# A change to a kernel

A Trainium2 kernel in Tile. Each change is traced through the code before it is run; then its result is given, and at the end why.

## The kernel

This version passes the check below. Parts that the changes do not touch are left out, as marked.

~~~python
import math
from contextlib import ExitStack
import concourse.bass as bass
import concourse.tile as tile
from concourse import mybir
from concourse._compat import with_exitstack
from concourse.masks import make_identity
F32 = mybir.dt.float32
F32R = mybir.dt.float32r
AF = mybir.ActivationFunctionType
ALU = mybir.AluOpType
AX = mybir.AxisListType
P = 128
HD = 16
HP = 32
KS = 4 * HD
HG = 4
EPS_LN = 1e-5
EPS = 1e-6
Q_B = 128.0
ROPE_BASE = 10000.0
TWO_PI_HI = 6.28125
TWO_PI_LO = 2.0 * math.pi - 6.28125
ROUND = 1.5 * 2.0**23
SIN_MAX = 3.1415925
@with_exitstack
def xattn_ffn(
# ... lines 28 to 33 left out
    wkv: bass.AP,
    wout: bass.AP,
    bout: bass.AP,
# ... lines 37 to 39 left out
):
    nc = tc.nc
    B, S, D = x.shape
    C = ctxT.shape[1]
    F = wfcT.shape[1]
    NT = S // P
    NTT = B * NT
    KD, KC, KF = D // P, C // P, F // P
    NH = D // HD
    NG = NH // HG
    NS = 4
    NU = NT * HG // 2
    LEAD = 12
# ... lines 53 to 58 stand in the diff
    big = ctx.enter_context(tc.tile_pool(name="big", bufs=1))
    small = ctx.enter_context(tc.tile_pool(name="small", bufs=4))
    dram = ctx.enter_context(tc.tile_pool(name="dram", bufs=1, space=bass.MemoryType.DRAM))
    x_sb = big.tile([P, NTT, D], F32, name="x_sb")
    wq_sb = big.tile([P, KD, D], F32, name="wq_sb", tag="w0")
    wkv_sb = big.tile([P, KC, 2 * D], F32, name="wkv_sb", tag="w1")
    wout_sb = big.tile([P, KD, D], F32, name="wout_sb")
    bout_sb = const.tile([P, D], F32, name="bout_sb")
    wfc_d = dram.tile([D, F], F32, name="wfc_d")
    wproj_d = dram.tile([F, D], F32, name="wproj_d")
    q_st, k_st = {}, {}
    q_d = [dram.tile([4 * D, S], F32, name=f"q_d{b}") for b in range(B)]
# ... lines 71 to 77 stand in the diff
    ps_v = attn.enter_context(tc.tile_pool(name="ps_v", bufs=1, space=PSUM))
    ps_t = attn.enter_context(tc.tile_pool(name="ps_t", bufs=1, space=PSUM))
    ordered = {
        mybir.EngineType.PE,
        mybir.EngineType.DVE,
# ... lines 83 to 87 left out
    def load_x(b, t0=0, n=NT):
        nc.sync.dma_start(
            x_sb[:, b * NT + t0 : b * NT + t0 + n, :],
            x[b, t0 * P : (t0 + n) * P, :].rearrange("(t p) d -> p t d", p=P),
        )
    ctx_tiles = {}
    def load_ctx(b):
        ctx_tiles[b] = apool.tile([P, KC, S], F32, name=f"c_sb{b}", tag="c_sb", bufs=1)
# ... lines 96 to 152 stand in the diff
        va_i = big.tile([P, NT, VW], F32, name=f"va{i}", tag=f"va{i}")
        nc.gpsimd.memset(va_i, 1.0)
        va.append(va_i)
    def rstd(var, scale, eps, n, name):
        r = small.tile([P, n], F32, name=name, tag=f"rstd{n}")
        nc.gpsimd.tensor_scalar(r, var, scale, eps, ALU.mult, ALU.add)
# ... lines 159 to 198 stand in the diff
            norms[b] = [small.tile([P, NT, 2], F32, name=f"mv1_{b}", tag="mv1")]
        mv = norms[b][0]
        st = small.tile([P, 6], F32, name=f"st1_{b}_{t}", tag="st1")
        nc.vector.bn_stats(st, x_sb[:, b * NT + t, :])
        nc.vector.bn_aggr(mv[:, t, :], st)
        if t == NT - 1:
            norms[b].append(rstd(mv[:, :, 1], 1.0, EPS_LN, NT, f"r1_{b}"))
    xh, xT = {}, {}
# ... lines 207 to 281 stand in the diff
        for n, st, d in (("k", k_st, k_d), ("q", q_st, q_d)):
            st[i] = big.tile([P, 2, S], F32R, name=f"{n}_st{i}", tag=f"{n}_st{i % NS}")
            nc.sync.dma_start(
                st[i].bitcast(F32),
                d[b][r0 : r0 + HG * KS, :].rearrange("(r p) s -> p r s", p=P),
            )
    half_rows = [slice(h * KS, (h + 1) * KS) for h in range(2)]
    mx = {}
    mrows = {}
    def logits(i, u):
        t, r = divmod(u, 2)
        lp = ps_s.tile([P, 2, S], F32, name=f"lp{i}_{u}", tag="s")
        for h, rows in enumerate(half_rows):
            nc.tensor.matmul(
                lp[:, h, :],
                q_st[i][rows, r, t * P : (t + 1) * P],
                k_st[i][rows, r, :],
                start=True,
                stop=True,
            )
        return lp
    def maxima(i, u, lp):
        t, r = divmod(u, 2)
        if u == 0:
            mx[i] = small.tile([P, NT, 2, 2], F32, name=f"mx{i}", tag="mx")
        nc.vector.tensor_reduce(mx[i][:, t, :, r], lp, AX.X, ALU.max, negate=True)
        if u == NU - 1:
            mp = mparts[i % 2].rearrange("p t (h c) -> p t h c", h=2)
            high = mp[:, :, :, 0:2]
            nc.vector.tensor_copy(high.bitcast(F32R), mx[i])
# ... lines 312 to 325 stand in the diff
        for h, rows in enumerate(half_rows):
            nc.tensor.matmul(
                sp[:, h, :],
                k_st[i][rows, r, c * P : (c + 1) * P],
                q_st[i][rows, r, :],
# ... lines 331 to 333 left out
        for h, rows in enumerate(half_rows):
            nc.tensor.matmul(
                sp[:, h, :], sel[rows, r, :], mrows[i][rows, :], start=False, stop=True
            )
        es = apool.tile([P, 2, S], F32, name=f"es{i}_{u}", tag="es", bufs=NES)
        nc.scalar.activation(es, sp, AF.Exp, scale=1.0 / math.sqrt(HD))
        return es
    def weigh(i, c, es, av):
        b, g = divmod(i, NG)
        for r in range(2):
            for h in range(2):
                j = 2 * r + h
                v0 = (g * HG + j) * VS
                nc.tensor.matmul(
                    av[j * HP : (j + 1) * HP, :],
                    va[b % 2][:, c, v0 : v0 + HP],
                    es[r][:, h, :],
                    start=c == 0,
# ... lines 352 to 358 stand in the diff
        nc.scalar.copy(avs, av)
        nc.sync.dma_start(av_d[b][g * P : (g + 1) * P, :], avs)
        if g == 0:
            aT[b] = big.tile([P, KD, S], F32, name=f"aT{b}", tag="aT", bufs=2)
        if g % 2 == 0:
            return
        rows = av_d[b][n * 2 * P : (n + 1) * 2 * P, :].rearrange("(h r) s -> h r s", r=HP)
        W = 2 * HG * S // P
        den = small.tile([P, W], F32, name=f"den{i}", tag="den", bufs=2)
        rec = rden_d[b][n * 2 * HG : (n + 1) * 2 * HG, :]
        def fetch():
            nc.sync.dma_start(den, rows[:, HD, :].rearrange("h (q w) -> h q w", w=W))
            nc.sync.dma_start(aT[b][:, n, :], rows[:, 0:HD, :])
        def invert():
            nc.vector.reciprocal(den, den)
            nc.sync.dma_start(rec.rearrange("h (q w) -> (h q) w", w=W), den)
        def spread():
# ... lines 376 to 395 stand in the diff
    gam_pr = const.tile([P, 3], F32, name="gam_pr")
    def chunk(c):
        if c < NW:
            k, n = divmod(c, FB)
            rows, cols = slice(k * P, (k + 1) * P), slice(n * 512, (n + 1) * 512)
# ... lines 401 to 416 stand in the diff
        low = apool.tile([P, D], F32, name=f"low{c}", tag="low", bufs=1)
# ... lines 418 to 436 stand in the diff
            f = len(wproj_sb)
            w = big.tile([P, 2, D], F32R, name=f"wproj{f}", tag=f"{n}_st{i % NS}")
            nc.sync.dma_start(
                w.bitcast(F32),
                wproj_d[f * P : (f + 2) * P, :].rearrange("(k p) n -> p k n", p=P),
            )
            for k in range(2):
                wproj_sb[f + k] = w[:, k, :]
    mv1, f1, dT = {}, {}, {}
    def stats(i):
        st = small.tile([P, 6], F32, name=f"st2_{i}", tag="st2")
        mv1[i] = small.tile([P, 2], F32, name=f"mv2_{i}", tag="mv2")
# ... lines 449 to 612 stand in the diff
    ps_h = ctx.enter_context(tc.tile_pool(name="ps_h", bufs=2, space=PSUM))
    ps_o = ctx.enter_context(tc.tile_pool(name="ps_o", bufs=1, space=PSUM))
    ps_x = ctx.enter_context(tc.tile_pool(name="ps_x", bufs=1, space=PSUM))
    ps_m = ctx.enter_context(tc.tile_pool(name="ps_m", bufs=1, space=PSUM))
    ones_r = fpool.tile([P, P], F32R, name="ones_r", bufs=1)
    wsum = fpool.tile([P, D], F32, name="wsum", bufs=1)
    hid, parts, acc, fin, outs, opre = {}, {}, {}, {}, {}, {}
    def xbank(name):
        return ps_x.tile([P, KD, P], F32, name=name, tag="x")
    def first(b, f):
        hp = ps_h.tile([P, S], F32, name=f"hp{b}_{f}", tag="h")
        for k in range(KD):
            for half in range(2):
                nc.tensor.matmul(
                    hp,
                    wfc_sb[k][:, f * P : (f + 1) * P],
                    dT[b][half][:, k, :],
                    start=half == 0 and k == 0,
                    stop=half == 1 and k == KD - 1,
# ... lines 632 to 634 left out
    def split(b, f):
        x = hid.pop((b, f))
        high = fpool.tile([P, S], F32R, name=f"hh{b}_{f}", tag="hh", bufs=UB)
        nc.scalar.copy(high, x)
        low = fpool.tile([P, S], F32R, name=f"hl{b}_{f}", tag="hl", bufs=UB)
        if f == 0:
            acc[b] = [
                fpool.tile([P, S], F32, name=f"acc{n}{b}", tag=f"acc{n}") for n in range(2)
            ]
            nc.scalar.activation(acc[b][1], x, AF.Square)
            nc.vector.tensor_tensor(low, x, high.bitcast(F32), ALU.subtract)
            acc[b].append(x)
        else:
            sq = fpool.tile([P, S], F32, name=f"sq{b}_{f}", tag="sq")
            nc.scalar.activation(sq, x, AF.Square)
            old = acc[b].pop() if f == 1 else acc[b][0]
            nc.vector.tensor_tensor(acc[b][0], old, x, ALU.add)
            nc.vector.tensor_tensor(low, x, high.bitcast(F32), ALU.subtract)
            nc.vector.tensor_tensor(acc[b][1], acc[b][1], sq, ALU.add)
        parts[b, f] = (high, low)
# ... lines 655 to 659 left out
        for half in range(2):
# ... lines 661 to 692 left out
    def centered(b, t):
        o = fpool.tile([P, D], F32, name=f"o{b}_{t}", tag="o", bufs=4)
        nc.vector.scalar_tensor_tensor(
            o, wsum, fin[b][0][:, 0, t : t + 1], outs[b][t], ALU.mult, ALU.add
        )
        opre[b, t] = o
    def finish(b, t):
        o = opre.pop((b, t))
        nc.vector.scalar_tensor_tensor(
            o, o, fin[b][1][:, t : t + 1], x_sb[:, b * NT + t, :], ALU.mult, ALU.add
# ... lines 703 to 705 left out
    with tc.manual_schedule(engines=ordered):
        gam4 = small.tile([P, NT], F32, name="gam4", tag="gam4")
        nc.gpsimd.tensor_scalar(gam4, ones[:, 0:NT], gam_pr[:, 0:1], None, ALU.mult)
        steps = [(b, f) for b in range(B) for f in range(KF)]
        todo = list(steps)
        after = {}
        ds = {}
        hold = 0
# ... lines 714 to 720 stand in the diff
                b, f = steps[n]
                first(b, f)
                split(b, f)
                if f == KF - 1 and b + 1 < B:
# ... lines 725 to 731 stand in the diff
                    i = (b + 1) * NT + t
                    if f == at[t] - 4:
                        stats(i)
# ... lines 735 to 741 stand in the diff
                column_sums()
            count = 0
            while todo and count < 2 and n >= hold:
                sb, sf = todo[0]
                m = sb * KF + sf
                if on and n - m < 2:
                    break
                if sb == B - 1 and sf >= KF - 2:
                    break
                todo.pop(0)
                count += 1
                for t in range(NT):
                    second(sb, sf, t)
                if sf == KF - 1:
                    hold = n + 3
                    for t in range(NT):
                        behind(n, lambda b=sb, t=t: centered(b, t))
                        behind(n + 1 + t, lambda b=sb, t=t: finish(b, t))
# ... lines 760 to 786 left out
):
# ... lines 788 to 790 left out
    D = np.shape(x)[-1]
# ... lines 792 to 795 left out
    wkv = np.asarray(L0_xattn_Wkv)
# ... lines 797 to 809 left out
    args = [
        nc.dram_tensor(k, a.shape, mybir.dt.from_np(a.dtype), kind="ExternalInput").ap()
        for k, a in arrays.items()
    ]
    args.append(nc.dram_tensor("out", np.shape(x), F32, kind="ExternalOutput").ap())
# ... lines 815 to 818 left out
~~~

## The check

Each version is built for the chip and then run in the instruction-level simulator with its race detector on. The run must end, and the outputs must be finite and agree with the reference within bounds. A version can fail by a data race, a semaphore race, a deadlock, NaN or inf, wrong values, a read of memory that it has not written, or a refusal by the build. The simulator fills memory that was never written with NaN and refuses most reads of bytes that still belong to an earlier tile. Tile gives a tile its slot at its first write; tiles of one tag take their slots in the order in which the code first writes them, while other ready work may be reordered; a deadlock over slots is found when the kernel is built.

## Change 1, to the kernel above

~~~diff
--- before.py
+++ after.py
@@ -53,6 +53,8 @@
     NES = 4
     VS = HD + 1
     FB = F // 512
+    XH = 3
+    RATE, RATE_END = 1.3, 1.1
     UB = 5
     PSUM = bass.MemoryType.PSUM
     const = ctx.enter_context(tc.tile_pool(name="const", bufs=1))
@@ -71,7 +73,7 @@
     k_d = [dram.tile([4 * D, S], F32, name=f"k_d{b}") for b in range(B)]
     av_d = [dram.tile([NG * P, S], F32, name=f"av_d{b}") for b in range(B)]
     rden_d = [dram.tile([NH, S], F32, name=f"rden_d{b}") for b in range(B)]
-    trig_d = [dram.tile([P, 2, S], F32, name=f"trig_d{b}") for b in range(B)]
+    trig_d = dram.tile([2, 2, HD // 2, B * S], F32, name="trig_d")
     attn = ExitStack()
     apool = attn.enter_context(tc.tile_pool(name="apool", bufs=2))
     ps_s = attn.enter_context(tc.tile_pool(name="ps_s", bufs=3, space=PSUM))
@@ -96,57 +98,56 @@
         nc.sync.dma_start(ctx_tiles[b], ctxT[b].rearrange("(k p) s -> p k s", p=P))
     def load_columns(dst, w, c0, c1):
         nc.sync.dma_start(dst[:, :, c0:c1], w[:, c0:c1].rearrange("(k p) n -> p k n", p=P))
-    def load_pos(b):
-        p = apool.tile([P, S], F32, name=f"pos{b}", tag="wch", bufs=3)
-        nc.sync.dma_start(
-            p, pos[:, b * S : (b + 1) * S].unsqueeze(0).to_broadcast([P // 2, 2, S])
-        )
-        return p
-    posb = [load_pos(0)]
-    load_x(0, 0, 2)
-    load_x(0, 2, 2)
+    TW = B * S // HD * 2
+    trig_sb = apool.tile([P, 4, TW], F32, name="trig_sb", tag="es", bufs=NES)
+    pos_sb = trig_sb[:, 0, :]
+    load_x(0, 0, 1)
+    for n in range(2):
+        nc.scalar.dma_start(
+            pos_sb[n * P // 2 : (n + 1) * P // 2, :],
+            pos.rearrange("a (c w) -> a c w", w=TW)
+            .unsqueeze(0)
+            .to_broadcast([4, 2, B * S // TW, TW]),
+        )
+    for t in range(1, NT):
+        load_x(0, t, 1)
+    ctx_tiles[0] = apool.tile([P, KC, S], F32, name="c_sb0", tag="c_sb", bufs=1)
+    nc.scalar.dma_start(ctx_tiles[0], ctxT[0].rearrange("(k p) s -> p k s", p=P))
+    load_columns(wkv_sb, wkv, 0, P)
     load_columns(wq_sb, wq, 0, P)
-    load_ctx(0)
-    load_columns(wkv_sb, wkv, 0, P)
-    load_columns(wq_sb, wq, P, D)
-    load_columns(wkv_sb, wkv, P, 2 * D)
-    nc.sync.dma_start(bout_sb, bout.to_broadcast([P, D]))
     ident = const.tile([P, P], F32, name="ident")
     make_identity(nc, ident)
     ones = const.tile([P, P], F32, name="ones")
     nc.gpsimd.memset(ones, 1.0)
     mhalf = const.tile([P, NT], F32, name="mhalf")
     nc.gpsimd.memset(mhalf, -0.5)
+    row = apool.tile([P, P], F32, name="row", tag="avs")
+    r4 = row.rearrange("p (n i c) -> p n i c", n=2, i=4)
+    for i in range(4):
+        nc.gpsimd.memset(r4[:, :, i, :], ROPE_BASE ** (-i / 4.0))
     col = const.tile([P, 2], F32, name="col")
-    for n in range(2):
-        row = apool.tile([P, P], F32, name=f"row{n}", tag="avs")
-        if n == 0:
-            r3 = row.rearrange("p (h i a) -> p h i a", i=4, a=2)
-            for i in range(4):
-                nc.gpsimd.memset(r3[:, :, i, :], ROPE_BASE ** (-i / 4.0))
-        else:
-            r3 = row.rearrange("p (h j r) -> p h j r", j=2, r=HD // 2)
-            for j in range(2):
-                nc.gpsimd.memset(r3[:, :, j, :], 2.0 * j - 1.0)
-        nc.vector.tensor_tensor(row, row, ident, ALU.mult)
-        nc.vector.tensor_reduce(col[:, n : n + 1], row, AX.X, ALU.add)
+    nc.gpsimd.memset(col[0 : P // 2, 1:2], math.pi / 2)
+    nc.gpsimd.memset(col[P // 2 : P, 1:2], 0.0)
+    nc.vector.tensor_tensor(row, row, ident, ALU.mult)
+    nc.vector.tensor_reduce(col[:, 0:1], row, AX.X, ALU.add)
     mparts = []
     for i in range(2):
         mp = apool.tile([P, NT, P], F32, name=f"mparts{i}", tag=f"mparts{i}", bufs=1)
         nc.gpsimd.memset(mp, 0.0)
         mparts.append(mp)
     sel_col = const.tile([P, 2], F32, name="sel_col")
-    nc.vector.tensor_reduce(
-        sel_col,
-        ident.rearrange("p (h c) -> p h c", h=2)[:, :, 0:4].rearrange(
-            "p h (l r) -> p r h l", r=2
-        ),
-        AX.XY,
-        ALU.add,
-    )
     sel = const.tile([P, 2, P], F32R, name="sel")
-    for r in range(2):
-        nc.vector.tensor_scalar(sel[:, r, :], ones, sel_col[:, r : r + 1], None, ALU.mult)
+    def make_sel():
+        nc.vector.tensor_reduce(
+            sel_col,
+            ident.rearrange("p (h c) -> p h c", h=2)[:, :, 0:4].rearrange(
+                "p h (l r) -> p r h l", r=2
+            ),
+            AX.XY,
+            ALU.add,
+        )
+        for r in range(2):
+            nc.vector.tensor_scalar(sel[:, r, :], ones, sel_col[:, r : r + 1], None, ALU.mult)
     VW = NH * VS + HD
     va = []
     for i in range(2):
@@ -159,40 +160,43 @@
         nc.gpsimd.tensor_tensor(r, r, mhalf[:, :n], ALU.pow)
         return r
     trig = big.tile([P, 2, 2, S], F32, name="trig", tag="w5")
-    def trig_table(b, pb, e):
-        ang = apool.tile([P, 2, S], F32, name=f"ang{b}", tag="es", bufs=NES)
-        e.tensor_scalar(ang[:, 0, :], pb, col[:, 0:1], math.pi / 2, ALU.mult, ALU.add)
-        e.tensor_scalar(ang[:, 1, :], pb, col[:, 0:1], col[:, 1:2], ALU.mult, ALU.mult)
+    def trig_tables():
+        ang, turns, sines = (trig_sb[:, n, :] for n in range(1, 4))
+        e = nc.vector
+        e.tensor_scalar(ang, pos_sb, col[:, 0:1], col[:, 1:2], ALU.mult, ALU.add)
+        e.tensor_scalar(turns, ang, 0.5 / math.pi, ROUND, ALU.mult, ALU.add)
+        e.tensor_scalar(turns, turns, ROUND, None, ALU.subtract)
+        for part in (TWO_PI_HI, TWO_PI_LO):
+            e.scalar_tensor_tensor(ang, turns, -part, ang, ALU.mult, ALU.add)
+        e.tensor_scalar(ang, ang, SIN_MAX, -SIN_MAX, ALU.min, ALU.max)
+        half = P // 2
+        nc.scalar.activation(sines, ang, AF.Sin)
+        nc.scalar.activation(turns[half:, :], ang[half:, :], AF.Sin, scale=-1.0)
+        for n, j, src in ((0, 0, sines), (0, 1, sines), (1, 0, turns), (1, 1, sines)):
+            nc.sync.dma_start(
+                trig_d[n, j].rearrange("r (c w) -> (r c) w", w=TW),
+                src[n * half : (n + 1) * half, :],
+            )
+    def load_trig(b):
         for n in range(2):
-            a = ang[:, n, :]
-            turns = apool.tile([P, S], F32, name=f"turns{b}_{n}", tag="avs")
-            e.tensor_scalar(turns, a, 0.5 / math.pi, ROUND, ALU.mult, ALU.add)
-            e.tensor_scalar(turns, turns, ROUND, None, ALU.subtract)
-            for part in (TWO_PI_HI, TWO_PI_LO):
-                if e is nc.vector:
-                    e.scalar_tensor_tensor(a, turns, -part, a, ALU.mult, ALU.add)
-                else:
-                    turn = apool.tile([P, S], F32, name=f"turn{b}_{n}_{part}", tag="low", bufs=1)
-                    e.tensor_scalar(turn, turns, part, None, ALU.mult)
-                    e.tensor_tensor(a, a, turn, ALU.subtract)
-            e.tensor_scalar(a, a, SIN_MAX, -SIN_MAX, ALU.min, ALU.max)
-        return ang
-    def trig_sin(b, ang):
-        if b == 0:
-            nc.scalar.activation(trig[:, 0, :, :], ang, AF.Sin)
-        else:
-            nc.scalar.activation(ang, ang, AF.Sin)
-            nc.sync.dma_start(trig_d[b], ang)
-    def load_trig(b):
-        nc.sync.dma_start(trig[:, b % 2, :, :], trig_d[b])
-    prologue = [True]
-    later = {}
-    def put_off(s, f):
-        later.setdefault(s, []).append(f)
+            nc.sync.dma_start(
+                trig[:, b % 2, n, :],
+                trig_d[n]
+                .rearrange("j r t -> (j r) t")[:, b * S : (b + 1) * S]
+                .unsqueeze(0)
+                .to_broadcast([P // HD, HD, S]),
+            )
+    later = {}, {}
+    def put_off(k, f, end=0):
+        later[end].setdefault(k, []).append(f)
+    def run(k, end=0):
+        for f in later[end].pop(k, []):
+            f()
     def bank(name):
         if prologue[0]:
             return ps_s.tile([P, 2, S], F32, name=name, tag="s")[:, 0, :]
         return ps_t.tile([P, S], F32, name=name, tag="t")
+    prologue = [True]
     norms = {}
     def norm1(b, t):
         if t == 0:
@@ -207,75 +211,107 @@
     def normed(b, t):
         tt = b * NT + t
         mv, r = norms[b]
-        xh[b, t] = apool.tile([P, D], F32, name=f"xh{tt}", tag="xh")
+        xh[b, t] = apool.tile([P, D], F32, name=f"xh{tt}", tag="xh", bufs=XH)
         nc.vector.tensor_scalar(
             xh[b, t], x_sb[:, tt, :], mv[:, t, 0:1], r[:, t : t + 1], ALU.subtract, ALU.mult
         )
-        nc.gpsimd.tensor_tensor(x_sb[:, tt, :], x_sb[:, tt, :], bout_sb, ALU.add)
-    def tokens(b, t, s):
-        if t == 0:
-            xT[b] = big.tile([P, KD, S], F32, name=f"xT{b}", tag="w4")
-        tp = bank(f"xtp{b}_{t}")
-        for k in range(KD):
-            nc.tensor.transpose(
-                tp[:, k * P : (k + 1) * P], xh[b, t][:, k * P : (k + 1) * P], ident
-            )
-        put_off(
-            s + 1,
-            lambda: nc.scalar.copy(
-                xT[b][:, :, t * P : (t + 1) * P], tp.rearrange("p (k n) -> p k n", k=KD)
-            ),
-        )
+    def add_bias(b, t):
+        nc.gpsimd.tensor_tensor(
+            x_sb[:, b * NT + t, :], x_sb[:, b * NT + t, :], bout_sb, ALU.add
+        )
+    def product(p, w, x, start, stop):
+        for j in range(P // HP):
+            nc.tensor.matmul(
+                p[j * HP : (j + 1) * HP, :],
+                w[:, j * HP : (j + 1) * HP],
+                x,
+                start=start,
+                stop=stop,
+            )
+    class Chore:
+        def __init__(self, name, steps, step, post, cost=1.0, ready=0):
+            self.name, self.steps, self.step, self.post = name, steps, step, post
+            self.cost, self.ready, self.done = cost, ready, 0
+        def go(self):
+            if self.done == 0:
+                self.p = bank(self.name)
+            self.step(self.p, self.done)
+            self.done += 1
+            return self.done == self.steps
+    def tokens(b, t, ready=0):
+        def step(tp, _):
+            if t == 0:
+                xT[b] = big.tile([P, KD, S], F32, name=f"xT{b}", tag="w4")
+            for k in range(KD):
+                nc.tensor.transpose(
+                    tp[:, k * P : (k + 1) * P], xh[b, t][:, k * P : (k + 1) * P], ident
+                )
+        def post(tp, k):
+            put_off(
+                k + 1,
+                lambda: nc.scalar.copy(
+                    xT[b][:, :, t * P : (t + 1) * P], tp.rearrange("p (k n) -> p k n", k=KD)
+                ),
+            )
+            if b > 0 and t + XH < NT:
+                put_off(k + 1, lambda: normed(b, t + XH), 1)
+        return Chore(f"xtp{b}_{t}", 1, step, post, 0.7, ready)
     SWAP = [(p // HD) * HD + (p + HD // 2) % HD for p in range(32)]
-    def heads(b, n, what, s):
+    def heads(b, n, what):
         name = f"{what}{b}_{n}"
-        p = bank(f"{what}p{b}_{n}")
-        src, w, kk = (xT[b], wq_sb, KD) if what == "q" else (ctx_tiles[b], wkv_sb, KC)
-        for k in range(kk):
-            nc.tensor.matmul(
-                p, w[:, k, n * P : (n + 1) * P], src[:, k, :], start=k == 0, stop=k == kk - 1
-            )
-        e = nc.vector if prologue[0] else nc.gpsimd
-        rot = apool.tile([P, S], F32, name=f"rot_{name}", tag="rot")
-        oth = apool.tile([P, S], F32, name=f"oth_{name}", tag="oth")
-        high = apool.tile([P, S], F32R, name=f"sh_{name}", tag="sh")
-        low = apool.tile([P, S], F32, name=f"sl_{name}", tag="sl")
-        dst = (q_d if what == "q" else k_d)[b][n * 4 * P : (n + 1) * 4 * P, :]
-        rows = dst.rearrange("(p k) s -> k p s", k=4)
-        def turn():
-            nc.scalar.copy(rot, p)
-            nc.vector.stream_shuffle(oth, p, SWAP)
-            e.tensor_tensor(oth, oth, trig[:, b % 2, 1, :], ALU.mult)
-            e.tensor_tensor(rot, rot, trig[:, b % 2, 0, :], ALU.mult)
-            e.tensor_tensor(rot, rot, oth, ALU.add)
-        def split():
-            nc.scalar.copy(high, rot)
-            e.tensor_tensor(low, rot, high.bitcast(F32), ALU.subtract)
-        def store(part, blocks):
-            for i in blocks:
-                nc.sync.dma_start(rows[i], part)
-        hs, ls = ((0, 2), (1, 3)) if what == "q" else ((0, 1), (2, 3))
-        put_off(s + 1, turn)
-        put_off(s + 4, split)
-        put_off(s + 5, lambda: store(high.bitcast(F32), hs))
-        put_off(s + 6, lambda: store(low, ls))
-    def values(b, t, s):
-        p = bank(f"vp{b}_{t}")
-        for k in range(KC):
-            nc.tensor.matmul(
+        steps = KD if what == "q" else KC
+        def step(p, k):
+            src, w = (xT[b], wq_sb) if what == "q" else (ctx_tiles[b], wkv_sb)
+            product(p, w[:, k, n * P : (n + 1) * P], src[:, k, :], k == 0, k == steps - 1)
+        def post(p, k):
+            e = nc.vector if prologue[0] else nc.gpsimd
+            rot = apool.tile([P, S], F32, name=f"rot_{name}", tag="rot")
+            oth = apool.tile([P, S], F32, name=f"oth_{name}", tag="oth")
+            high = apool.tile([P, S], F32R, name=f"sh_{name}", tag="sh")
+            low = apool.tile([P, S], F32, name=f"sl_{name}", tag="sl")
+            dst = (q_d if what == "q" else k_d)[b][n * 4 * P : (n + 1) * 4 * P, :]
+            rows = dst.rearrange("(p k) s -> k p s", k=4)
+            def swap():
+                nc.vector.stream_shuffle(oth, rot, SWAP)
+                e.tensor_tensor(oth, oth, trig[:, b % 2, 1, :], ALU.mult)
+                e.tensor_tensor(rot, rot, trig[:, b % 2, 0, :], ALU.mult)
+                e.tensor_tensor(rot, rot, oth, ALU.add)
+                if not prologue[0]:
+                    e.tensor_copy(high, rot)
+                    e.tensor_tensor(low, rot, high.bitcast(F32), ALU.subtract)
+            def split():
+                nc.scalar.copy(high, rot)
+                e.tensor_tensor(low, rot, high.bitcast(F32), ALU.subtract)
+            def store(part, blocks):
+                for i in blocks:
+                    nc.sync.dma_start(rows[i], part)
+            hs, ls = ((0, 2), (1, 3)) if what == "q" else ((0, 1), (2, 3))
+            put_off(k + 1, lambda: nc.scalar.copy(rot, p))
+            put_off(k + 1, swap, 1)
+            if prologue[0]:
+                put_off(k + 1, split, 1)
+            d = 1 if prologue[0] else 4
+            put_off(k + d, lambda: store(high.bitcast(F32), hs), 1)
+            put_off(k + d + (not prologue[0]), lambda: store(low, ls), 1)
+        return Chore(f"{what}p{name}", steps, step, post)
+    def values(b, t):
+        def step(p, k):
+            product(
                 p,
                 ctx_tiles[b][:, k, t * P : (t + 1) * P],
                 wkv_sb[:, k, D : 2 * D],
-                start=k == 0,
-                stop=k == KC - 1,
-            )
-        put_off(
-            s + 1,
-            lambda: nc.scalar.copy(
-                va[b % 2][:, t, 0 : NH * VS].rearrange("p (h d) -> p h d", d=VS)[:, :, 0:HD],
-                p.rearrange("p (h d) -> p h d", d=HD),
-            ),
-        )
+                k == 0,
+                k == KC - 1,
+            )
+        def post(p, k):
+            put_off(
+                k + 1,
+                lambda: nc.scalar.copy(
+                    va[b % 2][:, t, 0 : NH * VS].rearrange("p (h d) -> p h d", d=VS)[:, :, 0:HD],
+                    p.rearrange("p (h d) -> p h d", d=HD),
+                ),
+            )
+        return Chore(f"vp{b}_{t}", KC, step, post)
     def load_stacks(i):
         b, g = divmod(i, NG)
         r0 = g * HG * KS
@@ -312,14 +348,14 @@
             nc.vector.tensor_tensor(
                 mp[:, :, :, 2:4].bitcast(F32R), mx[i], high, ALU.subtract
             )
-    def place_maxima(i, s):
-        tp = bank(f"mtp{i}")
-        for t in range(NT):
-            nc.tensor.transpose(tp[:, t * P : (t + 1) * P], mparts[i % 2][:, t, :], ident)
-        def post():
+    def place_maxima(i):
+        def step(tp, _):
+            for t in range(NT):
+                nc.tensor.transpose(tp[:, t * P : (t + 1) * P], mparts[i % 2][:, t, :], ident)
+        def post(tp, k):
             mrows[i] = apool.tile([P, S], F32R, name=f"mrows{i}", tag="mrows")
-            nc.scalar.copy(mrows[i], tp)
-        put_off(s + 1, post)
+            put_off(k + 1, lambda: nc.scalar.copy(mrows[i], tp))
+        return Chore(f"mtp{i}", 1, step, post, 0.7)
     def exponentials(i, u):
         c, r = divmod(u, 2)
         sp = ps_s.tile([P, 2, S], F32, name=f"sp{i}_{u}", tag="s")
@@ -352,7 +388,7 @@
                     stop=c == NT - 1,
                 )
     aT = {}
-    def attended(i, av, s):
+    def attended(i, av, k):
         b, g = divmod(i, NG)
         n = g // 2
         avs = apool.tile([P, S], F32, name=f"avs{i}", tag="avs")
@@ -376,20 +412,24 @@
             rb = big.tile([P, S], F32, name=f"rb{i}", tag="rb")
             nc.sync.dma_start(rb, rec.unsqueeze(1).to_broadcast([2 * HG, HD, S]))
             nc.gpsimd.tensor_tensor(aT[b][:, n, :], aT[b][:, n, :], rb, ALU.mult)
-        put_off(s + 2, fetch)
-        put_off(s + 5, invert)
-        put_off(s + 7, spread)
-    def projected(b, t, p):
-        for k in range(KD):
-            nc.tensor.matmul(
+        put_off(k + 2, fetch, 1)
+        put_off(k + 6, invert, 1)
+        put_off(k + 7, spread, 1)
+    def projected(b, t, ready=0):
+        def step(p, k):
+            product(
                 p,
                 aT[b][:, k, t * P : (t + 1) * P],
                 wout_sb[:, k, :],
-                start=k == 0,
-                stop=k == KD - 1,
+                k == 0,
+                k == KD - 1,
             )
         tt = b * NT + t
-        return lambda: nc.vector.tensor_tensor(x_sb[:, tt, :], p, x_sb[:, tt, :], ALU.add)
+        def post(p, k):
+            put_off(
+                k + 1, lambda: nc.vector.tensor_tensor(x_sb[:, tt, :], p, x_sb[:, tt, :], ALU.add)
+            )
+        return Chore(f"op{b}_{t}", KD, step, post, 1.0, ready)
     NW = F // P
     wsums = const.tile([P, 2 * NW], F32, name="wsums")
     gam_fc = const.tile([P, 3], F32, name="gam_fc")
@@ -401,16 +441,17 @@
             return wfcT[rows, cols], wfc_d[rows, cols], gam_fc
         rows = slice((c - NW) * P, (c - NW + 1) * P)
         return wprojT[rows, :], wproj_d[rows, :], gam_pr
-    def sum_chunk(c, s):
+    def sum_chunk(c, k):
         w = apool.tile([P, D], F32, name=f"wm{c}", tag="wch", bufs=3)
         nc.sync.dma_start(w, chunk(c)[0])
         put_off(
-            s + 6,
+            k + 4,
             lambda: nc.vector.tensor_reduce(
                 wsums[:, c : c + 1], w, AX.X, ALU.add, apply_absolute_value=True
             ),
-        )
-    def sign_chunk(c, s):
+            1,
+        )
+    def sign_chunk(c, k):
         w = apool.tile([P, D], F32, name=f"ws{c}", tag="wch", bufs=3)
         src, dst, gam = chunk(c)
         nc.sync.dma_start(w, src)
@@ -418,19 +459,21 @@
         nc.gpsimd.tensor_scalar(low, w, gam[:, 2:3], None, ALU.is_lt)
         nc.gpsimd.tensor_scalar(w, w, gam[:, 1:2], None, ALU.is_gt)
         nc.gpsimd.tensor_tensor(w, w, low, ALU.subtract)
-        put_off(s + 6, lambda: nc.sync.dma_start(dst, w))
-    def mean_abs(layer, gam, s):
+        put_off(k + 4, lambda: nc.sync.dma_start(dst, w), 1)
+    def mean_abs(layer, gam):
         total = small.tile([P, 1], F32, name=f"total{layer}", tag="total")
         nc.vector.tensor_reduce(
             total, wsums[:, layer * NW : (layer + 1) * NW], AX.X, ALU.add
         )
-        gp = bank(f"gp{layer}")
-        nc.tensor.matmul(gp[:, 0:1], ones, total, start=True, stop=True)
-        def post():
-            nc.vector.tensor_scalar(gam[:, 0:1], gp[:, 0:1], 1.0 / (F * D), None, ALU.mult)
-            nc.vector.tensor_scalar(gam[:, 1:2], gam[:, 0:1], EPS, 0.5, ALU.add, ALU.mult)
-            nc.vector.tensor_scalar(gam[:, 2:3], gam[:, 1:2], -1.0, None, ALU.mult)
-        put_off(s + 1, post)
+        def step(gp, _):
+            nc.tensor.matmul(gp[:, 0:1], ones, total, start=True, stop=True)
+        def post(gp, k):
+            def f():
+                nc.vector.tensor_scalar(gam[:, 0:1], gp[:, 0:1], 1.0 / (F * D), None, ALU.mult)
+                nc.vector.tensor_scalar(gam[:, 1:2], gam[:, 0:1], EPS, 0.5, ALU.add, ALU.mult)
+                nc.vector.tensor_scalar(gam[:, 2:3], gam[:, 1:2], -1.0, None, ALU.mult)
+            put_off(k + 1, f)
+        return Chore(f"gp{layer}", 1, step, post, 0.3)
     wproj_sb = {}
     def load_second(i):
         for n in "kq":
@@ -449,164 +492,232 @@
         nc.vector.bn_stats(st, x_sb[:, i, :])
         nc.vector.bn_aggr(mv1[i], st)
         f1[i] = rstd(mv1[i][:, 1:2], 1.0 + EPS, EPS * EPS_LN, 1, f"r_a{i}")
-    def prepare(i, pool, tag):
-        d = pool.tile([P, D], F32, name=f"d{i}", tag=tag)
+    def prepare(i, pool, tag, bufs=2):
+        d = pool.tile([P, D], F32, name=f"d{i}", tag=tag, bufs=bufs)
         nc.vector.tensor_scalar(
             d, x_sb[:, i, :], mv1[i][:, 0:1], f1[i], ALU.subtract, ALU.mult
         )
         return d
-    def first_T(i, d, bank):
+    def first_T(i, d, tp):
         b, t = divmod(i, NT)
         if t == 0:
             dT[b] = (
                 big.tile([P, KD, S], F32R, name=f"dTh{b}", tag="aT", bufs=2),
                 big.tile([P, KD, S], F32R, name=f"dTl{b}", tag=f"va{b % 2}"),
             )
-        tp = bank(f"tp_d{i}")
         for k in range(KD):
             nc.tensor.transpose(tp[:, k, :], d[:, k * P : (k + 1) * P], ident)
-        high, low = (x[:, :, t * P : (t + 1) * P] for x in dT[b])
-        nc.scalar.copy(high, tp)
-        nc.vector.tensor_tensor(low, tp, high.bitcast(F32), ALU.subtract)
+        def split():
+            high, low = (x[:, :, t * P : (t + 1) * P] for x in dT[b])
+            nc.scalar.copy(high, tp)
+            nc.vector.tensor_tensor(low, tp, high.bitcast(F32), ALU.subtract)
+        return split
+    def first_chore(t, ready):
+        split = []
+        def step(p, _):
+            split.append(first_T(t, first_d.pop(t), p.rearrange("p (k n) -> p k n", k=KD)))
+        return Chore(f"tp_d{t}", 1, step, lambda p, k: put_off(k + 1, split[0]), 0.7, ready)
     n_groups = B * NG
-    def run(s):
-        for f in later.pop(s, []):
-            f()
+    n_units = n_groups * NU
+    k0 = -1000
+    def chore(c):
+        nonlocal k0
+        while not c.go():
+            pass
+        c.post(c.p, k0)
+        k0 += 1
+        run(k0)
+        run(k0, 1)
+    trig_tables()
     for t in range(NT):
         norm1(0, t)
-    for b in range(1, B):
-        posb.append(load_pos(b))
-    trig_sin(0, trig_table(0, posb[0], nc.vector))
-    normed(0, 0)
-    normed(0, 1)
-    s0 = -1000
-    steps = [
-        lambda s: heads(0, 0, "k", s),
-        lambda s: tokens(0, 0, s),
-        lambda s: tokens(0, 1, s),
-        lambda s: tokens(0, 2, s),
-        lambda s: tokens(0, 3, s),
-        None,
-        lambda s: heads(0, 0, "q", s),
-        lambda s: values(0, 0, s),
-        lambda s: values(0, 1, s),
-        lambda s: heads(0, 1, "k", s),
-        lambda s: values(0, 2, s),
-        lambda s: values(0, 3, s),
-        lambda s: heads(0, 1, "q", s),
-    ]
-    for n, step in enumerate(steps):
-        run(s0)
-        if step:
-            step(s0)
-        if n in (1, 2):
-            normed(0, n + 1)
-        s0 += 1
-    angs = [trig_table(b, posb[b], nc.vector if b < 3 else nc.gpsimd) for b in range(1, B)]
-    for n in range(4):
-        run(s0)
-        s0 += 1
+    load_trig(0)
+    load_columns(wkv_sb, wkv, D, 2 * D)
+    load_columns(wkv_sb, wkv, P, D)
+    load_columns(wq_sb, wq, P, D)
+    for t in range(XH):
+        normed(0, t)
+    prologue[0] = False
+    first_keys = heads(0, 0, "k")
+    while not first_keys.go():
+        pass
+    prologue[0] = True
+    for t in range(NT):
+        chore(tokens(0, t))
+        if t + XH < NT:
+            normed(0, t + XH)
+    first_keys.post(first_keys.p, k0)
+    chore(heads(0, 0, "q"))
     load_stacks(0)
+    make_sel()
     load_x(1)
-    for n in range(4):
-        run(s0)
-        s0 += 1
-    assert not later
-    for i in range(1, 4):
-        load_stacks(i)
-    nc.sync.dma_start(wout_sb, wout.rearrange("(k p) n -> p k n", p=P))
+    nc.sync.dma_start(bout_sb, bout.to_broadcast([P, D]))
+    for t in range(NT):
+        chore(values(0, t))
+    prologue[0] = False
     lps = {}
+    fill = [heads(0, 1, "k"), heads(0, 1, "q")]
     for n in range(LEAD + 2):
+        k0 += 1
+        if n == 8:
+            load_stacks(1)
+        run(k0)
         if n < LEAD:
             lps[n] = logits(*divmod(n, NU))
         if n > 0 and n - 1 < LEAD:
             maxima(*divmod(n - 1, NU), lps.pop(n - 1))
-        if n == NU + 1:
-            place_maxima(0, 0)
-            run(1)
-    for b in range(1, B):
-        trig_sin(b, angs[b - 1])
-    prologue[0] = False
-    av, es = {}, {}
-    for s in range(n_groups * NU + 3):
-        i, u = divmod(s, NU)
-        b, g = divmod(i, NG)
-        on = i < n_groups
-        run(s)
-        if u == 2 and i > 0:
-            attended(i - 1, av.pop(i - 1), s)
-        if on:
-            if u == 3 and 4 <= i + 3 < n_groups:
+        run(k0, 1)
+        if fill and n < LEAD - 2:
+            if fill[0].go():
+                fill[0].post(fill[0].p, k0)
+                fill.pop(0)
+        if n == LEAD:
+            c = place_maxima(0)
+            c.go()
+            c.post(c.p, k0)
+    assert not fill
+    nc.sync.dma_start(wout_sb, wout.rearrange("(k p) n -> p k n", p=P))
+    k0 += 1
+    for d in later:
+        for k in sorted(d):
+            d.setdefault(max(k - k0, 0), []).extend(d.pop(k))
+    stream = []
+    for s in range(n_units):
+        stream.append(("s", s))
+        if s + LEAD < n_units:
+            stream.append(("l", s + LEAD))
+    bursts = [stream[j : j + 3] for j in range(0, len(stream), 3)]
+    burst_of = {x: k for k, burst in enumerate(bursts) for x in burst}
+    def when(i, u=0):
+        return burst_of["s", i * NU + u]
+    def prepared(b, ready):
+        yield [tokens(b, t, ready) for t in range(NT)] + [
+            heads(b, n, w) for n in range(2) for w in "kq"
+        ] + [values(b, t) for t in range(NT)]
+        yield [heads(b, 2, w) for w in "kq"]
+        yield [heads(b, 3, w) for w in "kq"]
+    def projections(b):
+        return [projected(b, t, when((b + 1) * NG + 2, 4)) for t in range(NT)]
+    queue = [heads(0, n, w) for n in (2, 3) for w in "kq"]
+    queue += sum(prepared(1, when(2)), [])
+    a, c2, c3 = prepared(2, when(NG))
+    op = projections(0)
+    queue += a + op[:2] + c2 + op[2:] + c3
+    a, c2, c3 = prepared(3, when(2 * NG))
+    queue += a + projections(1) + c2 + c3
+    n_prep = len(queue)
+    queue += projections(2)
+    queue += [first_chore(t, when(n_groups - 2, 2 * t + 1) + 1) for t in range(NT)]
+    n_queue = len(queue)
+    loads_behind = {
+        f"kpk{b}_3": lambda b=b: (load_ctx(b + 1), load_trig(b + 1)) for b in range(B - 1)
+    }
+    urgent = []
+    due = []
+    av, es, first_d = {}, {}, {}
+    open_chore = None
+    credit = 0.0
+    for k, burst in enumerate(bursts):
+        run(k)
+        for kind, s in burst:
+            i, u = divmod(s, NU)
+            if kind == "l":
+                lp = logits(i, u)
+                maxima(i, u, lp)
+                if u == NU - 1:
+                    urgent.append((k + 1, place_maxima(i)))
+                continue
+            b, g = divmod(i, NG)
+            if i == 0 and u in (2, 5):
+                load_stacks(2 + u // 4)
+            if u == 6 and 4 <= i + 3 < n_groups:
                 load_stacks(i + 3)
+            if i in (0, 4) and u == 0:
+                load_x(2 + i // 4)
+            if b == 0 and g < 2 and u % 2 == 0 and (g == 0 or u // 2 < XH):
+                (norm1 if g == 0 else normed)(1, u // 2)
+            if b < 2 and g >= 6 and u % 2 == 0 and (g == 6 or u // 2 < XH):
+                (norm1 if g == 6 else normed)(b + 2, u // 2)
+            if g == 5 and u % 2 == 0:
+                add_bias(b, u // 2)
+            if u in (2, 6):
+                c = 2 * i + u // 4
+                if c < 2 * NW:
+                    sum_chunk(c, k)
+                c -= 18
+                if 0 <= c < 2 * NW:
+                    sign_chunk(c, k)
+            if u == 6 and i in (8, 16):
+                urgent.append((k, mean_abs(i // 8 - 1, (gam_fc, gam_pr)[i // 8 - 1])))
+            if b == B - 1:
+                if g >= NG - NS and u == NU - 1:
+                    load_second(i)
+                if g == 4 and u == 0:
+                    wfc_sb = []
+                    for n, tag in enumerate(("w0", "w1", "w4", "w5")):
+                        wfc_sb.append(big.tile([P, F], F32R, name=f"wfc{n}", tag=tag))
+                        nc.sync.dma_start(wfc_sb[n].bitcast(F32), wfc_d[n * P : (n + 1) * P, :])
+                if g == 5 and u < NT:
+                    stats(u)
+                if g == 6 and u % 2 == 0:
+                    first_d[u // 2] = prepare(u // 2, apool, "xh", XH)
             es[u] = exponentials(i, u)
-        ahead = divmod(s + LEAD, NU)
-        if ahead[0] < n_groups:
-            lp = logits(*ahead)
-            maxima(*ahead, lp)
-        if on and b + 1 < B:
-            if g == 2 and u < NT:
-                norm1(b + 1, u)
-            if g == 3 and u in (0, 2, 3, 5):
-                normed(b + 1, (0, None, 1, 2, None, 3)[u])
-        if u % 2:
-            j, c = (i, (u - 3) // 2) if u > 1 else (i - 1, NT - 1)
-            if 0 <= j < n_groups:
-                if c == 0:
-                    av[j] = ps_v.tile([P, S], F32, name=f"av{j}", tag="v")
-                weigh(j, c, (es[2 * c], es[2 * c + 1]), av[j])
-        if not on:
-            continue
-        if i == 0 and u == 0:
-            load_x(2)
-        if i == 1 and u == 0:
-            load_x(3)
-        if g == 3 and u == 0 and b + 1 < B:
-            load_trig(b + 1)
-            load_ctx(b + 1)
-        if u in (2, 6):
-            c = 2 * i + u // 4
-            if c < 2 * NW:
-                sum_chunk(c, s)
-            c -= 18
-            if 0 <= c < 2 * NW:
-                sign_chunk(c, s)
-        if u == 5 and i + 1 < n_groups:
-            place_maxima(i + 1, s)
-        elif u == 6 and i == 8:
-            mean_abs(0, gam_fc, s)
-        elif u == 6 and i == 16:
-            mean_abs(1, gam_pr, s)
-        elif g in (0, 2) and u in (0, 2):
-            heads(b, 2 + g // 2, "kq"[u // 2], s)
-        elif g in (4, 6) and u in (0, 2) and b + 1 < B:
-            heads(b + 1, (g - 4) // 2, "kq"[u // 2], s)
-        elif g == 3 and u in (1, 3, 4, 6) and b + 1 < B:
-            tokens(b + 1, (None, 0, None, 1, 2, None, 3)[u], s)
-        elif g in (5, 7) and u in (1, 3) and b + 1 < B:
-            values(b + 1, g - 5 + u // 2, s)
-        elif b > 0 and (g, u) in ((1, 6), (1, 7), (3, 7), (5, 7)):
-            t = ((1, 6), (1, 7), (3, 7), (5, 7)).index((g, u))
-            put_off(s + 1, projected(b - 1, t, bank(f"op{b - 1}_{t}")))
-        if b == B - 1 and g == 5 and u < NT:
-            stats(u)
-        if b == B - 1 and g >= 6 and u in (0, 2):
-            first_d = prepare(2 * (g - 6) + u // 2, apool, "xh")
-        if b == B - 1 and g >= 6 and u in (1, 3):
-            first_T(
-                2 * (g - 6) + u // 2,
-                first_d,
-                lambda name: ps_t.tile([P, KD, P], F32, name=name, tag="t"),
-            )
-        if b == B - 1 and g >= NG - NS and u == NU - 1:
-            load_second(i)
-        if b == B - 1 and g == 4 and u == 0:
-            wfc_sb = []
-            for k, tag in enumerate(("w0", "w1", "w4", "w5")):
-                wfc_sb.append(big.tile([P, F], F32R, name=f"wfc{k}", tag=tag))
-                nc.sync.dma_start(wfc_sb[k].bitcast(F32), wfc_d[k * P : (k + 1) * P, :])
+            if u % 2:
+                due.append((k + 1, i, u // 2, (es[u - 1], es[u])))
+        run(k, 1)
+        while due and due[0][0] <= k:
+            _, j, c, e = due.pop(0)
+            if c == 0:
+                av[j] = ps_v.tile([P, S], F32, name=f"av{j}", tag="v")
+            weigh(j, c, e, av[j])
+            if c == NT - 1:
+                put_off(k + 1, lambda j=j, k=k: attended(j, av.pop(j), k + 1))
+        credit = min(credit + (RATE if n_queue - len(queue) < n_prep else RATE_END), 3.0)
+        used_bank = False
+        next_urgent = urgent[0][0] if urgent else 10**6
+        g_next = min(
+            (burst_of["l", j * NU + NU - 1] + 1
+             for j in range(n_groups)
+             if ("l", j * NU + NU - 1) in burst_of and burst_of["l", j * NU + NU - 1] + 1 >= k),
+            default=10**6,
+        )
+        next_urgent = min(next_urgent, g_next)
+        while True:
+            if open_chore is None:
+                if urgent and urgent[0][0] <= k:
+                    if used_bank:
+                        break
+                    open_chore = urgent.pop(0)[1]
+                    open_chore.urgent = True
+                elif queue and queue[0].ready <= k and not used_bank and credit >= queue[0].cost:
+                    c = queue[0]
+                    if next_urgent <= k or c.steps > 2.2 * (next_urgent - k):
+                        break
+                    open_chore = queue.pop(0)
+                    open_chore.urgent = False
+                else:
+                    break
+            left = open_chore.steps - open_chore.done
+            must = open_chore.urgent or next_urgent - k <= 1
+            if not must and credit < open_chore.cost:
+                break
+            credit -= open_chore.cost
+            if open_chore.go():
+                if open_chore.name in loads_behind:
+                    put_off(k + 1, loads_behind[open_chore.name], 1)
+                open_chore.post(open_chore.p, k)
+                open_chore = None
+                used_bank = True
+    assert not queue and not urgent and open_chore is None, (len(queue), len(urgent))
+    for _, j, c, e in due:
+        weigh(j, c, e, av[j])
+    for k in sorted(later[0].keys() | later[1].keys()):
+        run(k)
+        run(k, 1)
+    attended(n_groups - 1, av.pop(n_groups - 1), 0)
     nc.scalar.activation(small.tile([P, 1], F32, name="gelu_1", tag="gelu_1"), ones[:, 0:1], AF.Gelu)
-    left = sorted(later)
-    run(left[0])
+    left = sorted(later[1])
+    run(left[0], 1)
     order.__exit__(None, None, None)
     attn.close()
     fpool = ctx.enter_context(tc.tile_pool(name="fpool", bufs=2))
@@ -714,7 +825,7 @@
         def behind(n, f):
             after.setdefault(n, []).append(f)
         for n, s in enumerate(left[1:]):
-            behind(2 + n, lambda s=s: run(s))
+            behind(2 + n, lambda s=s: run(s, 1))
         for n in range(len(steps) + 4):
             on = n < len(steps)
             if on:
@@ -725,7 +836,17 @@
                     behind(n + 1, lambda b=b: totals(b))
             if on and b == 0 and 6 <= f < 6 + NT:
                 t = f - 6
-                projected(B - 1, t, xbank(f"op{B - 1}_{t}").rearrange("p k n -> p (k n)"))()
+                p = xbank(f"op{B - 1}_{t}").rearrange("p k n -> p (k n)")
+                for k in range(KD):
+                    nc.tensor.matmul(
+                        p,
+                        aT[B - 1][:, k, t * P : (t + 1) * P],
+                        wout_sb[:, k, :],
+                        start=k == 0,
+                        stop=k == KD - 1,
+                    )
+                i = (B - 1) * NT + t
+                nc.vector.tensor_tensor(x_sb[:, i, :], p, x_sb[:, i, :], ALU.add)
             if on and b + 1 < B:
                 at = (10, 11, 13, 14) if b == 0 else (6, 9, 12, 14)
                 for t in range(NT):
@@ -735,7 +856,7 @@
                     elif f == at[t] - 2:
                         ds[i] = prepare(i, fpool, "d")
                     elif f == at[t]:
-                        first_T(i, ds.pop(i), xbank)
+                        first_T(i, ds.pop(i), xbank(f"tp_d{i}"))()
             if n == 3:
                 nc.vector.tensor_copy(ones_r, ones)
             if n == 7:
~~~

### Trace

1. The diff, in order.
   - Constants `XH = 3`, `RATE`, `RATE_END`. `trig_d` becomes one DRAM tile `[2, 2, 8, B*S]`.
   - Prologue loads reordered. `trig_sb` takes tag `es`. `row`/`col` refilled. `make_sel` deferred.
   - `trig_tables`/`load_trig` replace the per-batch tables. `later` becomes two dictionaries, start and end of a burst.
   - Tag `xh` gets 3 slots. `add_bias` is separated. `product` writes PSUM in four 32-partition strips.
   - `Chore` objects replace direct calls for tokens, heads, values, maxima, projections, `mean_abs` and `first_chore`.
   - The main loop runs over bursts of three stream items, with a credit-driven `queue` and an `urgent` list. `load_stacks` moves to `u == 6`.
   - The tail projection is written out in full, and `first_T` returns its split.

2. Sizes. The four-entry `at` tuples give NT = 4, S = 512. `wfc_sb` has four rows of tags and chunks are 512 wide, so D = 512 and KD = 4. With these, HD = 16 and HG = 4 give NH = 32, NG = 8, NU = 8. Norms for `b + 2` with `b < 2`, and `prepared(1..3)`, give B = 4. KC is not printed.

3. Trig layout. Is the partition order consistent? TW = 4*512/16*2 = 256. Partition n*64 + i*16 + a*8 + c holds position block c of axis a. `row` gives frequency i on `(n i c)` with c = 16. The store writes `(r c)` with 8 blocks, so r = 2i + a, which matches the old `(i a)` order. Cosine rows get pi/2 and the negative sine comes from `turns` with scale -1. `trig_sb` is 4*256*4 = 4096 bytes, exactly one `es` slot. Consistent.

4. `product` strips. Does one strip's start clear another's bits? Outputs are at 0, 32, 64 and 96. The Trainium skill's PSUM page says the zero region is the bank times the written quadrants, so each strip keeps its own accumulation. All four use K = 128, so there is no second row tile.

5. First keys. `first_keys` opens in `ps_t` while `prologue[0]` is False, and is posted with it True. Its swap, split and both stores run inside the next chore's `run(k0, 1)`, in list order. `load_stacks(0)` comes after. In `fill`, heads(0,1) k takes KC trips and q takes 4. For KC = 2, q ends at n = 5, its stores fall at n = 9 and 10, and `load_stacks(2)` at (0, 2) follows them. Fine.

6. Slots of `xh`. normed 0, 1, 2 precede tokens(0,0), and normed(0,3) comes after its transpose. For b > 0, normed(b,3) is put at k+1 after tokens(b,0). One bank per burst puts tokens(b,3) no earlier than k+3. Covered.

7. Space. `xh` grows by 2048 bytes. With KC = 2:
   - `big`: 32768 + 4*8192 (w0, w1, w4, w5) + 8192 (wout) + 32768 (stacks) + 16384 (aT) + 17920 (va) + 2048 (rb) = 142848.
   - `apool`: 4096 + 16384 + 4096 + 6144 + 4096 + 16384 + 6144 + 2048 + 4096 = 63488.
   - `const` about 4384, printed `small` about 1664.
   - Total 212384 against about 208 KiB. It fits on the printed tiles; unprinted small tags are unknown.
   KC = 3 or 4 would already have overflowed the passing code, so KC is 1 or 2. The `w1` tile shared with an 8192-byte `wfc` row matches KC = 2.

8. Who writes `q_d` before each `load_stacks`? Group 4 of batch 0 reads rows 1024..1279, which belong to heads(0, 2). The load is `if u == 6 and 4 <= i + 3`, so i = 1, s = 14. In the stream, s sits at position 2s = 28, hence burst 9. It is issued inside the burst's item loop, before `run(k, 1)`.

9. When do those stores come? `post` with `prologue[0]` False has d = 4. The high part is `put_off(k + 4, ..., 1)` and the low part k + 5, also at the end. The finish of q2 must therefore be at burst 4 or earlier for high, and 3 or earlier for low.

10. The credit loop with KC = 2. Urgent places: l(1,7) = 15 sits at position 7, burst 2, so urgent at 3. l(2,7) = 23 sits at position 23, burst 7, so urgent at 8.
   - k=1: 1.6; second step, done, 0.6. Stores at 5 and 6.
   - k=2: 1.9; next urgent 3, and q2 has 4 > 2.2*1, so break.
   - k=3: capped 3.0; the urgent transpose costs 0.7 and uses the bank, 2.3.
   - k=4: capped 3.0; next urgent 8, three steps of q2, 0.
   - k=5: 1.3; fourth step, `post` at 5.
   Stores of q2: high at the end of burst 9, low at the end of burst 10.

11. So `load_stacks(4)` in burst 9 is traced before either store of `q_d[0]` rows 1024..1535. Does a dependency save it? Tile orders accesses as the code gives them; the later stores become write-after-read behind the load. No earlier write covers those rows, so the load copies unwritten DRAM into `q_st[4]`. `k_st[4]` is good, its stores being at 5 and 6.

12. Does KC = 1 change this? k2 ends at 0. q2 opens at 1 (4 > 4.4 is false), and at k=2 `must` finishes it. Stores come at 6 and 7, ahead of burst 9. The finding therefore rests on KC = 2, the likely value by step 7.

13. Consequence. `logits(4, 0)` multiplies NaN from `q_st[4]`. The maxima, the exponentials and `av` for group 4 carry NaN to `aT`, then to `x_sb` and the output. Likely no slot deadlock comes first.

14. Other places, briefly. `add_bias` at g = 5 is after every normed of that batch and before its projections. `load_x(2)` and `load_x(3)` precede norm1 at g = 6. About 148 units of prep credit at 1.3 per burst end well within 167 bursts, so the queue assertion does not look threatened.

15. Weighing. The early `load_stacks(4)` happens on every schedule if KC = 2, while space is tight but fits on printed lines. The forecast is unwritten DRAM rows, filled with NaN, entering the attention logits.

Verdict before the run: it produces NaN or inf (chance of passing: 24 in 100).

### Result

The version produced NaN or inf.

~~~text
NonfiniteError: q_d0_73 has 131072 nan elements, 100%
~~~

## Trying a fix

Step 11 found it: `q_d0_73` is `q_d[0]`, and 131072 elements are the 256 rows by 512 of one `load_stacks`; 100% means neither half was stored. By the same count, likely with KC = 2, group 28 repeats it: stores end bursts 137 and 138, load in 137.

~~~diff
--- before.py
+++ after.py
@@ -631,6 +631,6 @@
             if i == 0 and u in (2, 5):
                 load_stacks(2 + u // 4)
-            if u == 6 and 4 <= i + 3 < n_groups:
-                load_stacks(i + 3)
+            if u == 2 and 4 <= i + 2 < n_groups:
+                load_stacks(i + 2)
             if i in (0, 4) and u == 0:
                 load_x(2 + i // 4)
~~~

Group 4 now loads in burst 12, after stores in 9 and 10; group 28 in burst 140, after 137 and 138. Each load still stands five stream positions before its first `logits`, and its slot's previous group had its last `exponentials` earlier. Credits, queue and SBUF space are unchanged. The loads have less lead, which costs no order. The remaining risk is a value error that the NaN hid, or a KC other than 2. Chance of passing: 85 in 100.

The patched version passed the check.

The pass confirms that tracing the loads later removes the refused read; it was not run on a chip. The patch cures the order, and gives up four units of prefetch lead for each group from 4 on. The group 28 fault was counted, never seen in a run. KC = 2 rests on left-out lines. The order still hangs on `credit`: two bursts separate the low store from the load in both counted cases, and no assertion guards `load_stacks`.

## Why change 1 failed

The deciding rule is the code's trace order with Tile's dependency tracking: a store traced after a load of the same rows only waits behind that load. A chip would be harmed too: by that order the load takes whatever the DRAM held (not run).

The old kernel fixed the order: `heads` at unit 2, stores at units 7 and 8, `load_stacks(4)` at unit 11.

The trace in hindsight. The forecast was right, and steps 8 to 11 decided it. The recount of burst and credit agrees with steps 8 and 10.

Step 13 goes too far: "The maxima, the exponentials and `av` for group 4 carry NaN" to the output. The message names the source of the load, so the check likely stopped there.

Steps 8 to 13 followed one load closely, and no step carried the count to the later batches, where by the count the stores for group 28 come late as well.

KC = 2 was inferred in step 7 from a space sum that leaves out unprinted tags, and from the shared `w1` tile. The result supports it over KC = 1, whose stores at 6 and 7 would precede the load. KC = 4 would also fail before the patch: q2 ends at 6, stores at 10 and 11. The space doubt is settled, since the build reached the simulator. The patched version's pass fits the count, with the load of group 4 moved to burst 12.

To carry over. When fixed-position producers become queued work while their consumers stay at fixed positions, compute the latest traced position of each write, deferral included, and compare it with the first read that needs those bytes. Tile's tracking cannot make an earlier-traced read wait for a later-traced write.
